# First-batch start of the fused decoder kernel: earlier x and wk loads through a borrowed buffer, decay masks interleaved with the v stages, and moved waits on the weight splits

A Trainium2 kernel in raw Bass, reviewed for correctness before it was run.

## The reference

~~~python
import numpy as np
import jax
import jax.numpy as jnp
def _softmax(x, axis=-1):
    return jax.nn.softmax(x, axis=axis)
def _gelu(x):
    return jax.nn.gelu(x, approximate=True)
def _silu(x):
    return jax.nn.silu(x)
def _sigmoid(x):
    return jax.nn.sigmoid(x)
def _layernorm(x, axis=-1, eps=1e-05):
    m = jnp.mean(x, axis=axis, keepdims=True)
    v = jnp.var(x, axis=axis, keepdims=True)
    return (x - m) / jnp.sqrt(v + eps)
def _scatter_add(tgt, idx, src, axis=0):
    return tgt.at[idx].add(src)
def _segment_sum(src, seg, n):
    return jax.ops.segment_sum(src, seg, n)
kernel_name = 'mk_decoder_postln_d1_seqx_r4_445c36'
def setup_inputs(seed: int=0):
    np.random.seed(seed)
    _w = jnp.asarray
    def _rec_inputs():
        import jax
        import jax.numpy as jnp
        _rk = jax.random.key(seed)
        x = 7.22e-05 + 1 * jax.random.normal(jax.random.fold_in(_rk, 1), (4, 512, 512), jnp.float32)
        _lenS = 512 - jax.random.randint(jax.random.fold_in(_rk, 7), (4,), 0, max(1, 512 // 4) + 1, jnp.int32)
        _lenS2 = 512 - jax.random.randint(jax.random.fold_in(_rk, 8), (4,), 0, max(1, 512 // 4) + 1, jnp.int32)
        _ctx_1024P = jax.random.normal(jax.random.fold_in(_rk, 11), (4, 16, 256), jnp.float32)
        _ctx_1024c = jax.random.dirichlet(jax.random.fold_in(_rk, 511), 0.3 * jnp.ones((16,), jnp.float32), (4, 512))
        _ctx_1024t = jnp.einsum('bsk,bkd->bsd', _ctx_1024c, _ctx_1024P)
        _ctx_1024t = _ctx_1024t * jax.lax.rsqrt(jnp.mean(jnp.square(_ctx_1024t)) + 1e-12) * 0.953939
        ctx_1024 = 2.81802e-05 + 1.00001 * (_ctx_1024t + 0.3 * jax.random.normal(jax.random.fold_in(_rk, 611), (4, 512, 256), jnp.float32))
        return (x, ctx_1024)
    x, ctx_1024 = _rec_inputs()
    def _L0_attn_setup():
        import jax, jax.numpy as jnp
        import numpy as np
        EPS = 1e-05
        CHUNK = 128
        def lightning_attn(q, k, v, ld, chunk=CHUNK):
            b, n, h, d = q.shape
            nc = n // chunk
            idx = jnp.arange(chunk)
            diff = idx[:, None] - idx[None, :]
            mask = diff >= 0
            D = jnp.exp(ld[:, None, None] * jnp.where(mask, diff, 0)) * mask
            q_decay = jnp.exp(ld[None, :] * (idx + 1)[:, None])
            k_decay = jnp.exp(ld[None, :] * (chunk - 1 - idx)[:, None])
            chunk_decay = jnp.exp(ld * chunk)
            qc = jnp.moveaxis(q.reshape(b, nc, chunk, h, d), 1, 0)
            kc = jnp.moveaxis(k.reshape(b, nc, chunk, h, d), 1, 0)
            vc = jnp.moveaxis(v.reshape(b, nc, chunk, h, d), 1, 0)
            def step(S, inp):
                qb, kb, vb = inp
                scores = jnp.einsum('bchd,bshd->bhcs', qb, kb) * D[None]
                o_intra = jnp.einsum('bhcs,bshd->bchd', scores, vb)
                o_inter = jnp.einsum('bchd,bhde->bche', qb, S) * q_decay[None, :, :, None]
                S_new = chunk_decay[None, :, None, None] * S + jnp.einsum('bshd,bshe->bhde', kb * k_decay[None, :, :, None], vb)
                return (S_new, o_intra + o_inter)
            S0 = jnp.zeros((b, h, d, d), dtype=q.dtype)
            S_final, oc = jax.lax.scan(step, S0, (qc, kc, vc))
            out = jnp.moveaxis(oc, 0, 1).reshape(b, n, h, d)
            return (out, S_final)
        def group_rmsnorm_fused_gate(o, gate, w, num_heads):
            b, n, d = o.shape
            hd = d // num_heads
            o = o * jax.nn.sigmoid(gate)
            og = o.reshape(b, n, num_heads, hd)
            og = og * jax.lax.rsqrt(jnp.mean(og * og, axis=-1, keepdims=True) + EPS)
            return og.reshape(b, n, d) * w
        key = jax.random.key(seed)
        ks = jax.random.split(key, 10)
        B, N, D, H = (2, 1024, 512, 16)
        HD = D // H
        s = 1.0 / np.sqrt(D)
        x = jax.random.normal(ks[0], (B, N, D), dtype=jnp.float32)
        log_decay = -jax.random.uniform(ks[1], (H,), dtype=jnp.float32, minval=0.01, maxval=1.0)
        Wq = jax.random.normal(ks[2], (D, D), dtype=jnp.float32) * s
        Wk = jax.random.normal(ks[3], (D, D), dtype=jnp.float32) * s
        Wv = jax.random.normal(ks[4], (D, D), dtype=jnp.float32) * s
        Wo = jax.random.normal(ks[5], (D, D), dtype=jnp.float32) * s
        Wg1 = jax.random.normal(ks[6], (D, HD), dtype=jnp.float32) * s
        Wg2 = jax.random.normal(ks[7], (HD, D), dtype=jnp.float32) / np.sqrt(HD)
        norm_w = jnp.ones((D,), dtype=jnp.float32)
        return {'x': x, 'log_decay': log_decay, 'Wq': Wq, 'Wk': Wk, 'Wv': Wv, 'Wo': Wo, 'Wg1': Wg1, 'Wg2': Wg2, 'norm_w': norm_w}
    _L0_attn_all = _L0_attn_setup()
    _L0_attn_in = {k: v for k, v in _L0_attn_all.items() if k in ('log_decay', 'Wq', 'Wk', 'Wv', 'Wo', 'Wg1', 'Wg2', 'norm_w')}
    del _L0_attn_all
    def _L0_xattn_setup():
        import jax, jax.numpy as jnp
        import numpy as np
        key = jax.random.key(seed)
        ks = jax.random.split(key, 6)
        B, L, N, C, D = (8, 128, 512, 256, 128)
        return {'teacher_logits': jax.random.normal(ks[0], (B, L, N), dtype=jnp.float32), 'teacher_features': jax.random.normal(ks[1], (B, N, C), dtype=jnp.float32), 'Wq': jax.random.normal(ks[2], (D, C), dtype=jnp.float32) * (1.0 / np.sqrt(C)), 'bq': jnp.zeros((D,), dtype=jnp.float32), 'Wk': jax.random.normal(ks[3], (D, C), dtype=jnp.float32) * (1.0 / np.sqrt(C)), 'bk': jnp.zeros((D,), dtype=jnp.float32)}
    _L0_xattn_all = _L0_xattn_setup()
    _L0_xattn_in = {k: v for k, v in _L0_xattn_all.items() if k in ('Wq', 'bq', 'Wk', 'bk')}
    del _L0_xattn_all
    def _L0_ffn_setup():
        import jax, jax.numpy as jnp
        import numpy as np
        B, S, H, I = (1, 64, 512, 1536)
        def _quantized_matmul(x, w, scale):
            wq = w.astype(jnp.float8_e4m3fn).astype(x.dtype)
            y = jnp.einsum('bsi,io->bso', x, wq)
            return y * scale
        key = jax.random.key(seed)
        ks = jax.random.split(key, 7)
        return {'x': jax.random.normal(ks[0], (B, S, H), dtype=jnp.float32), 'gate_w': jax.random.normal(ks[1], (H, I), dtype=jnp.float32) * 0.02, 'up_w': jax.random.normal(ks[2], (H, I), dtype=jnp.float32) * 0.02, 'down_w': jax.random.normal(ks[3], (I, H), dtype=jnp.float32) * 0.02, 'gate_scale': jax.random.uniform(ks[4], (I,), dtype=jnp.float32, minval=0.5, maxval=1.5), 'up_scale': jax.random.uniform(ks[5], (I,), dtype=jnp.float32, minval=0.5, maxval=1.5), 'down_scale': jax.random.uniform(ks[6], (H,), dtype=jnp.float32, minval=0.5, maxval=1.5)}
    _L0_ffn_all = _L0_ffn_setup()
    _L0_ffn_in = {k: v for k, v in _L0_ffn_all.items() if k in ('gate_w', 'up_w', 'down_w', 'gate_scale', 'up_scale', 'down_scale')}
    del _L0_ffn_all
    return {'x': x, 'ctx_1024': ctx_1024, 'L0_attn_log_decay': _L0_attn_in['log_decay'], 'L0_attn_Wq': _L0_attn_in['Wq'], 'L0_attn_Wk': _L0_attn_in['Wk'], 'L0_attn_Wv': _L0_attn_in['Wv'], 'L0_attn_Wo': _L0_attn_in['Wo'], 'L0_attn_Wg1': _L0_attn_in['Wg1'], 'L0_attn_Wg2': _L0_attn_in['Wg2'], 'L0_attn_norm_w': _L0_attn_in['norm_w'], 'L0_xattn_Wq': _L0_xattn_in['Wq'], 'L0_xattn_bq': _L0_xattn_in['bq'], 'L0_xattn_Wk': _L0_xattn_in['Wk'], 'L0_xattn_bk': _L0_xattn_in['bk'], 'L0_ffn_gate_w': _L0_ffn_in['gate_w'], 'L0_ffn_up_w': _L0_ffn_in['up_w'], 'L0_ffn_down_w': _L0_ffn_in['down_w'], 'L0_ffn_gate_scale': _L0_ffn_in['gate_scale'], 'L0_ffn_up_scale': _L0_ffn_in['up_scale'], 'L0_ffn_down_scale': _L0_ffn_in['down_scale']}
def reference(x, ctx_1024, L0_attn_log_decay, L0_attn_Wq, L0_attn_Wk, L0_attn_Wv, L0_attn_Wo, L0_attn_Wg1, L0_attn_Wg2, L0_attn_norm_w, L0_xattn_Wq, L0_xattn_bq, L0_xattn_Wk, L0_xattn_bk, L0_ffn_gate_w, L0_ffn_up_w, L0_ffn_down_w, L0_ffn_gate_scale, L0_ffn_up_scale, L0_ffn_down_scale):
    import jax
    import jax.numpy as jnp
    def _L0_attn_ref(x, log_decay, Wq, Wk, Wv, Wo, Wg1, Wg2, norm_w):
        import jax, jax.numpy as jnp
        import numpy as np
        EPS = 1e-05
        CHUNK = 128
        def lightning_attn(q, k, v, ld, chunk=CHUNK):
            b, n, h, d = q.shape
            nc = n // chunk
            idx = jnp.arange(chunk)
            diff = idx[:, None] - idx[None, :]
            mask = diff >= 0
            D = jnp.exp(ld[:, None, None] * jnp.where(mask, diff, 0)) * mask
            q_decay = jnp.exp(ld[None, :] * (idx + 1)[:, None])
            k_decay = jnp.exp(ld[None, :] * (chunk - 1 - idx)[:, None])
            chunk_decay = jnp.exp(ld * chunk)
            qc = jnp.moveaxis(q.reshape(b, nc, chunk, h, d), 1, 0)
            kc = jnp.moveaxis(k.reshape(b, nc, chunk, h, d), 1, 0)
            vc = jnp.moveaxis(v.reshape(b, nc, chunk, h, d), 1, 0)
            def step(S, inp):
                qb, kb, vb = inp
                scores = jnp.einsum('bchd,bshd->bhcs', qb, kb) * D[None]
                o_intra = jnp.einsum('bhcs,bshd->bchd', scores, vb)
                o_inter = jnp.einsum('bchd,bhde->bche', qb, S) * q_decay[None, :, :, None]
                S_new = chunk_decay[None, :, None, None] * S + jnp.einsum('bshd,bshe->bhde', kb * k_decay[None, :, :, None], vb)
                return (S_new, o_intra + o_inter)
            S0 = jnp.zeros((b, h, d, d), dtype=q.dtype)
            S_final, oc = jax.lax.scan(step, S0, (qc, kc, vc))
            out = jnp.moveaxis(oc, 0, 1).reshape(b, n, h, d)
            return (out, S_final)
        def group_rmsnorm_fused_gate(o, gate, w, num_heads):
            b, n, d = o.shape
            hd = d // num_heads
            o = o * jax.nn.sigmoid(gate)
            og = o.reshape(b, n, num_heads, hd)
            og = og * jax.lax.rsqrt(jnp.mean(og * og, axis=-1, keepdims=True) + EPS)
            return og.reshape(b, n, d) * w
        b, n, d = x.shape
        H = log_decay.shape[0]
        hd = d // H
        q = jax.nn.silu(jnp.einsum('bnd,de->bne', x, Wq).reshape(b, n, H, hd))
        k = jax.nn.silu(jnp.einsum('bnd,de->bne', x, Wk).reshape(b, n, H, hd))
        v = jax.nn.silu(jnp.einsum('bnd,de->bne', x, Wv).reshape(b, n, H, hd))
        o, _ = lightning_attn(q, k, v, log_decay)
        o = o.reshape(b, n, d)
        gate = jnp.einsum('bnk,kd->bnd', jnp.einsum('bnd,dk->bnk', x, Wg1), Wg2)
        o = group_rmsnorm_fused_gate(o, gate, norm_w, H)
        return jnp.einsum('bnd,de->bne', o, Wo)
    def _L0_xattn_ref(teacher_logits, teacher_features, Wq, bq, Wk, bk):
        import jax, jax.numpy as jnp
        import numpy as np
        query = jnp.einsum('bnc,dc->bnd', teacher_features, Wq) + bq
        key = jnp.einsum('bnc,dc->bnd', teacher_features, Wk) + bk
        energy = jnp.einsum('bnd,bmd->bnm', query, key)
        attention = jax.nn.softmax(energy, axis=-1)
        x_m = jnp.einsum('bln,bmn->blm', teacher_logits, attention)
        return x_m
    def _L0_ffn_ref(x, gate_w, up_w, down_w, gate_scale, up_scale, down_scale):
        import jax, jax.numpy as jnp
        import numpy as np
        B, S, H, I = (1, 64, 512, 1536)
        def _quantized_matmul(x, w, scale):
            wq = w.astype(jnp.float8_e4m3fn).astype(x.dtype)
            y = jnp.einsum('bsi,io->bso', x, wq)
            return y * scale
        gate = jax.nn.silu(_quantized_matmul(x, gate_w, gate_scale))
        up = _quantized_matmul(x, up_w, up_scale)
        fuse = gate * up
        return _quantized_matmul(fuse, down_w, down_scale)
    x = _layernorm(x + _L0_attn_ref(x, L0_attn_log_decay, L0_attn_Wq, L0_attn_Wk, L0_attn_Wv, L0_attn_Wo, L0_attn_Wg1, L0_attn_Wg2, L0_attn_norm_w), axis=-1)
    x = _layernorm(x + _L0_xattn_ref(x, ctx_1024, L0_xattn_Wq, L0_xattn_bq, L0_xattn_Wk, L0_xattn_bk), axis=-1)
    x = _layernorm(x + _L0_ffn_ref(x, L0_ffn_gate_w, L0_ffn_up_w, L0_ffn_down_w, L0_ffn_gate_scale, L0_ffn_up_scale, L0_ffn_down_scale), axis=-1)
    return x
_drawn_inputs = setup_inputs
def setup_inputs(seed=0):
    import zlib
    import numpy as np
    out = dict(_drawn_inputs(seed))
    spreads = {'L0_attn_norm_w': (1.0, 0.2), 'L0_xattn_bq': (0.0, 0.1), 'L0_xattn_bk': (0.0, 0.1)}
    factors = {}
    for name, (base, spread) in spreads.items():
        noise = np.random.default_rng([zlib.crc32(name.encode()), seed]).standard_normal(out[name].shape)
        drawn = base * np.exp(spread * noise) if base else spread * noise
        out[name] = jnp.asarray(drawn.astype(out[name].dtype))
    for name, factor in factors.items():
        out[name] = (out[name] * factor).astype(out[name].dtype)
    return out
~~~

## The kernel before

This version passed the check below.

Parts that the change does not touch are left out, as marked.

~~~python
from contextlib import ExitStack
import concourse.bass as bass
from concourse import mybir
F32 = mybir.dt.float32
F32R = mybir.dt.float32r
F16 = mybir.dt.float16
BF16 = mybir.dt.bfloat16
U32 = mybir.dt.uint32
I32 = mybir.dt.int32
ALU = mybir.AluOpType
ACT = mybir.ActivationFunctionType
AX_X = mybir.AxisListType.X
P = 128
B, N, D = 4, 512, 512
H, HD = 16, 32
C = N // P
K = D // P
G = K
J = P // HD
CTX = 256
KC = CTX // P
FF = 1536
FT = FF // P
EPS = 1e-5
X2_SCALE = 1024.0
FUSE_TOP = 2.0 ** 15
GROUP_SCALE = HD * 256.0
PA_USES = C + C + 2 * G
B5_USES = 1 + 3 * G
XP_USES = 24
PREP = 9
def f32v(ap):
    return ap.bitcast(F32)
def build(nc, x, ctx_in, ld, wq, wk, wv, wo, wg1, wg2, nw, xwq, xbq, xwk, xbk,
# ... lines 35 to 37 left out
    x1_dram = nc.dram_tensor("x1_scratch", (B * C, P, D), F32, kind="Internal").ap()
# ... lines 39 to 42 left out
    with ExitStack() as top:
        def sem(name):
            return top.enter_context(nc.semaphore(name))
        def sb(name, shape, dt=F32, stack=top):
            return stack.enter_context(nc.sbuf_tensor(name, shape, dt))
        bank = [top.enter_context(nc.psum_tensor(f"bank{i}", [P, 512], F32)) for i in range(8)]
# ... lines 49 to 56 left out
        with ExitStack() as ph:
# ... lines 58 to 118 left out
            diff_i = osq[:, 0, :].bitcast(I32)
            diff = osq[:, 1, :]
            ramp_i = qd[:, 0, :].bitcast(I32)
            ramp = qd[:, 1, :]
            wq_loaded, wk_loaded, wv_loaded, wo_loaded = (
                sem("wq_loaded"), sem("wk_loaded"), sem("wv_loaded"), sem("wo_loaded"))
            small_loaded = sem("small_loaded")
            g1raw_loaded, g2raw_loaded, ld_loaded = sem("g1raw_loaded"), sem("g2raw_loaded"), sem("ld_loaded")
            const_done, iota_done, tables_done, masks_exp = (
                sem("const_done"), sem("iota_done"), sem("tables_done"), sem("masks_exp"))
            masks_done, ramps_done, wo_scaled = sem("masks_done"), sem("ramps_done"), sem("wo_scaled")
            wqk_hi_done, wqk_lo_done, wvo_hi_done, wg_hi_done, wlo_done = (
                sem("wqk_hi_done"), sem("wqk_lo_done"), sem("wvo_hi_done"), sem("wg_hi_done"), sem("wlo_done"))
            ident_zero, blocks_step, ldn_done, qb_zero = (
                sem("ident_zero"), sem("blocks_step"), sem("ldn_done"), sem("qb_zero"))
            xin_loaded = [sem(f"xin{i}_loaded") for i in range(2)]
            y_loaded = [sem(f"y{i}_loaded") for i in range(2)]
            x1_stored = [sem(f"x1_{i}_stored") for i in range(2)]
            raw_loaded = [sem(f"raw{i}_loaded") for i in range(2)]
            magic_exp, magic_ready, raw_added, prep_done = (
                sem("magic_exp"), sem("magic_ready"), sem("raw_added"), sem("prep_done"))
            pa_ps, pa_done, xth_done, tanh_done = sem("pa_ps"), sem("pa_done"), sem("xth_done"), sem("tanh_done")
            b5_ps, b5_done, g1h_done = sem("b5_ps"), sem("b5_done"), sem("g1h_done")
            qhi_done, q_split, khi_done, k_split = sem("qhi_done"), sem("q_split"), sem("khi_done"), sem("k_split")
            kd_ready, qd_ready = sem("kd_ready"), sem("qd_ready")
            sc_ps, probs_done, pv_done, og_done = sem("sc_ps"), sem("probs_done"), sem("pv_done"), sem("og_done")
            state_step, state_ready = sem("state_step"), sem("state_ready")
            sq_ready, ss_ready = sem("sq_ready"), sem("ss_ready")
            ss_scaled, rs_ready, ogn_ready = sem("ss_scaled"), sem("rs_ready"), sem("ogn_ready")
            ot_ps, oth_done, ot_done, wo_ps, y_done = (
                sem("ot_ps"), sem("oth_done"), sem("ot_done"), sem("wo_ps"), sem("y_done"))
            mv_ready, var_ready, rstd_ready, x1_ready = (
                sem("mv_ready"), sem("var_ready"), sem("rstd_ready"), sem("x1_ready"))
            V0 = C + 2
            def pa_use(name, i):
                if name == "v":
                    return V0 + i
                return (C if i == 0 else V0 + C + 2 * (i - 1)) + (name == "k")
            def pa_result(b, n):
                return PA_USES * (b + 1) + n + 1
            def pa_free(b, n):
# ... lines 160 to 169 left out
            def heads(b, nb):
                st = []
                for g in range(G):
# ... lines 173 to 178 left out
                    if g < G - 1:
                        st += [("q", b, g + 1, (b, g, 0)), ("gate", b, g), ("k", b, g + 1, (b, g, 1)),
                               ("values", b, g, 2), ("values", b, g, 3), ("gated", b, g)]
                    elif nb is not None:
                        st += [("x", nb, 0), ("x", nb, 1), ("values", b, g, 0), ("x", nb, 2), ("x", nb, 3),
                               ("gate", b, g), ("q", nb, 0, (b, g, 1)), ("prep", b, 2 * g + 2),
                               ("k", nb, 0, (b, g, 2)), ("values", b, g, 3), ("gated", b, g)]
                return st
            def outputs_and_values(b, nb):
                outs = [] if b is None else [
                    [], [("turned", b, 0)], [("out", b, 0), ("turned", b, 1)],
                    [("out", b, 1), ("turned", b, 2)], [("out", b, 2), ("turned", b, 3)], [("out", b, 3), ("end", b)]]
                ins = [] if nb is None else [
                    [("g1", nb)], [("v", nb, 0), ("prep", nb, 0), ("v", nb, 1)], [("v", nb, 2)], [("v", nb, 3)],
                    [("scores", nb, 0, 0)], [("k_turned", nb, 0)]]
                st = [] if b is None else [("norm", b, G - 1)]
                for i in range(6):
                    st += (ins[i] if ins else []) + (outs[i] if outs else [])
                return st
            def first_batch_start():
                return [("setup", 0, 0), ("x", 0, 0), ("x", 0, 1), ("x", 0, 2), ("x", 0, 3), ("setup", 0, 1),
                        ("q", 0, 0, None), ("k", 0, 0, None), ("setup", 0, 2), ("v", 0, 0), ("prep", 0, 0), ("v", 0, 1),
                        ("v", 0, 2), ("v", 0, 3), ("g1", 0), ("scores", 0, 0, 0), ("k_turned", 0, 0)]
            def last_batch():
                b, g = B - 1, G - 1
                st = heads(b, None)
                loads = st.index(("k", b, g, (b, g - 1, 1))) + 1
                return st[:loads] + [("X", "loads")] + st[loads:] + [
                    ("X", "weights"), ("values", b, g, 0), ("X", "ctx"), ("values", b, g, 1), ("gate", b, g),
                    ("X", "qk"), ("values", b, g, 2), ("prep", b, 2 * g + 2), ("values", b, g, 3),
                    ("X", "en", 0, 1), ("gated", b, g), ("norm", b, g), ("X", "x1t", 0, 1), ("X", "en", 2, 3),
                    ("X", "x1t", 2, 3), ("X", "at", 0, 1), ("turned", b, 0), ("X", "at", 2, 3), ("out", b, 0),
                    ("X", "squares", 0),
                    ("turned", b, 1), ("X", "xm", 0), ("out", b, 1), ("X", "squares", 1),
                    ("turned", b, 2), ("X", "xm", 1), ("out", b, 2), ("X", "squares", 2),
                    ("turned", b, 3), ("X", "xm", 2), ("out", b, 3), ("end", b), ("X", "squares", 3),
                    ("X", "xm", 3), ("X", "norms"), ("X", "x2t", 0, 1), ("X", "x2t", 2, 3), ("X", "scales")]
            def run(eng, stage, x_stage, inner_tile, down_tile):
# ... lines 217 to 239 left out
        with ExitStack() as ph:
# ... lines 241 to 286 left out
            SQ = 2 * 3 * K
            SQ_ACT, SQ_DVE = 4, 14
# ... lines 289 to 297 left out
            HIGHS = ([CT + k for k in range(KC)] + [QK, QK + 1] + [x1t_use(t) for t in range(C)]
# ... lines 299 to 309 left out
            X_STAGES = [[], [], [("ctx",)], [("qk",)], [("en", 0, 1), ("x1t", 0, 1)], [("en", 2, 3), ("x1t", 2, 3)],
# ... lines 311 to 326 left out
            def sync_phase2(sp):
                def first_loads():
                    sp.wait_ge(pa_ps, PA_USES * (B + 1))
                    sp.dma_start(xw_raw[:, 0, :], xwq).then_inc(xw_loaded, 16)
                    sp.dma_start(xw_raw[:, 1, :], xwk).then_inc(xw_loaded, 16)
# ... lines 332 to 401 left out
            def scalar_phase2(act):
                def high(b, n, dst, src, **kw):
                    act.wait_ge(xp_ps, xp_result(b, n))
                    nc.scalar.activation(dst, src, **kw).then_inc(xhi_done, 1)
                def blocks(b, n):
                    return xp(b, n)[:].rearrange("p (k c) -> p k c", k=K)
                def x_stage(b, st):
                    if st[0] == "weights":
                        act.wait_ge(xw_ps, 1)
                        for i in range(2):
                            nc.scalar.activation(xw_hi[:, i, :, :],
                                                 bank[0][:, i * CTX:(i + 1) * CTX].rearrange("p (k c) -> p k c", k=KC),
                                                 ACT.Copy, scale=(-1.0, 1.0)[i]).then_inc(xwh_done, 1)
                    elif st[0] == "squares":
                        act.wait_ge(og_done, 1 + B * G)
# ... lines 417 to 446 left out
                def fuse_high(i, f):
                    act.wait_ge(gu_done, 2 + i * FT + f + 1)
                    nc.scalar.activation(fu_hi[:, f, :], fu[:, f % 2, :], ACT.Copy).then_inc(fhi_done, 1)
                def inner_tile(i, f):
                    if f == 0:
# ... lines 452 to 462 left out
            def tensor_phase2(pe):
# ... lines 464 to 479 left out
                def three(out_, a_hi, a_lo, b_hi, b_lo, ks):
# ... lines 481 to 484 left out
                    return mm
                def turn(b, n, src, ks):
                    pe.wait_ge(xp_done, xp_free(b, n))
                    for k in ks:
# ... lines 489 to 562 left out
            def vector_phase2(dve):
# ... lines 564 to 578 left out
                def finish_scales():
# ... lines 580 to 588 left out
                    for f in range(1, FT, 2):
                        nc.vector.tensor_scalar(wdn[:, f, :], wdn[:, f, :], back[:, f:f + 1], None, ALU.mult
                                                ).then_inc(wdn_done, 1)
                def low(b, n, dst, hi, src, scale=None, bias=None):
                    dve.wait_ge(xhi_done, xhi(b, n))
                    if scale is None and bias is None:
# ... lines 595 to 708 left out
                    if t >= 1:
                        stats3(i, t - 1)
                    if t >= 2:
                        norm3(i, t - 2)
                    if t == C - 1:
                        stats3(i, t)
                        norm3(i, t - 1)
                        norm3(i, t)
                return x_stage, inner_tile, down_tile
        with nc.Block() as block:
            @block.sync
            def _(sp):
                sp.dma_start(wq_raw, wq.rearrange("(k p) n -> p k n", p=P)).then_inc(wq_loaded, 16)
                def load_x(b, t):
                    sp.dma_start(xin[:, t % 2, :], x_t[b * C + t]).then_inc(xin_loaded[t % 2], 16)
                def load_raw(b, r):
                    n = b * PREP + r
                    if r < 6:
                        src = (gate_t, up_t)[r // 3][b, :, (r % 3) * 512:(r % 3 + 1) * 512]
                    else:
                        src = down_t[b * 3 + (r - 6)]
                    sp.wait_ge(prep_done, n + 1 if r == 0 else n)
                    sp.dma_start(raw[:, r % 2, :], src).then_inc(raw_loaded[r % 2], 16)
                def load_y(b, c):
                    sp.wait_ge(x1_stored[c % 2], 32 * b + 16 * (c // 2) + 16)
                    sp.dma_start(y[:, c % 2, :], x_t[b * C + c]).then_inc(y_loaded[c % 2], 16)
                def store_x1(b, c):
                    sp.wait_ge(x1_ready, b * C + c + 1)
                    sp.dma_start(x1_dram[b * C + c], y[:, c % 2, :]).then_inc(x1_stored[c % 2], 16)
                def stage(name, b, *a):
                    if name == "x":
                        t = a[0]
                        if isinstance(b, int) and t < 2:
                            load_x(b, t)
                        if t >= 2:
                            sp.wait_ge(pa_ps, pa_result(b, t - 2))
                            load_x(b, t)
                        if isinstance(b, int) and t == 3:
                            sp.dma_start(wk_raw, wk.rearrange("(k p) n -> p k n", p=P)).then_inc(wk_loaded, 16)
                            load_raw(b, 0)
                            load_raw(b, 1)
                    elif name == "prep":
                        if a[0] + 2 < PREP:
                            load_raw(b, a[0] + 2)
                        elif a[0] == PREP - 1 and not isinstance(b, int):
                            load_raw(b + 1, 0)
                            load_raw(b + 1, 1)
                    elif name == "scores" and a == (0, 1):
                        if not isinstance(b, int):
                            for t in range(2):
                                sp.wait_ge(pa_ps, pa_result(b, t + 2))
                                load_x(b + 1, t)
                    elif name == "scores" and a == (G - 1, 0):
                        sp.wait_ge(wlo_done, K + 3)
                        load_y(b, 0)
                        load_y(b, 1)
                    elif name == "out" and a[0] >= 1:
                        store_x1(b, a[0] - 1)
                        if a[0] + 1 < C:
# ... lines 768 to 772 left out
            def _(pool):
                def set_up(part):
                    if part == 0:
                        nc.gpsimd.memset(ident[:], 0.0).then_inc(ident_zero, 1)
                        nc.gpsimd.iota(diff_i, pattern=[[1, P]], base=0, channel_multiplier=-1).then_inc(iota_done, 1)
                        nc.gpsimd.iota(ramp_i, pattern=[[1, P]], base=0, channel_multiplier=0).then_inc(iota_done, 1)
# ... lines 779 to 797 left out
                    elif part == 1:
                        for k in range(K):
                            pool.wait_ge(wvo_hi_done, k + 1)
                            nc.gpsimd.tensor_tensor(w_lo["wv"][:, k, :], wv_raw[:, k, :], f32v(w_hi["wv"][:, k, :]),
                                                    ALU.subtract).then_inc(wlo_done, 1)
                        pool.wait_ge(tables_done, 1)
                    elif part == 2:
                        pool.wait_ge(wg_hi_done, 2)
                        nc.gpsimd.tensor_tensor(wg1_lo[:], g1raw, f32v(wg1_hi[:]), ALU.subtract).then_inc(wlo_done, 1)
                        for r in (2, 3):
                            pool.wait_ge(wlo_done, K + r - 1)
                            q = slice(r * HD, (r + 1) * HD)
                            nc.gpsimd.tensor_tensor(wg2_st[q, :], g2raw[q, :], f32v(wg2_st[q, :]), ALU.subtract
                                                    ).then_inc(wlo_done, 1)
                        pool.wait_ge(wlo_done, K + 3)
                        for h in range(H):
                            pool.wait_ge(masks_exp, h + 1)
                            dh = decay[:, h // J, h % J, :]
                            nc.gpsimd.affine_select(out=dh, in_=dh, compare_op=ALU.is_ge,
                                                    fill=0.0, base=0, pattern=[[1, P]], channel_multiplier=-1
                                                    ).then_inc(masks_done, 1)
                        for k in range(K):
                            pool.wait_ge(wvo_hi_done, K + k + 1)
                            nc.gpsimd.tensor_tensor(w_lo["wo"][:, k, :], wo_raw[:, k, :], f32v(w_hi["wo"][:, k, :]),
                                                    ALU.subtract).then_inc(wlo_done, 1)
                def stage(name, b, *a):
                    if name == "setup":
# ... lines 825 to 874 left out
            def _(act):
                def set_up(part):
                    if part == 0:
                        act.dma_start(ldb[:], ld.rearrange("(a h) -> a h", a=1).to_broadcast([P, H])
                                      ).then_inc(ld_loaded, 16)
                        for j in range(J):
                            act.dma_start(ldp[j * HD:(j + 1) * HD, :],
                                         ld.rearrange("(g j) -> j g", j=J)[j:j + 1, :].to_broadcast([HD, G]),
                                         allow_slow_non_contiguous=True).then_inc(ld_loaded, 16)
                        act.dma_start(wv_raw, wv.rearrange("(k p) n -> p k n", p=P)).then_inc(wv_loaded, 16)
                        act.dma_start(nw_p[:], nw.rearrange("(k p) -> p k", p=P), allow_slow_non_contiguous=True
                                      ).then_inc(small_loaded, 16)
                        for r in range(4):
                            act.dma_start(g1raw[:, :, r * HD:(r + 1) * HD], wg1.rearrange("(k p) c -> p k c", p=P)
                                          ).then_inc(g1raw_loaded, 16)
                            act.dma_start(g2raw[r * HD:(r + 1) * HD, :], wg2).then_inc(g2raw_loaded, 16)
                        act.dma_start(wo_raw, wo.rearrange("(k p) n -> p k n", p=P)).then_inc(wo_loaded, 16)
                    elif part == 1:
                        act.wait_ge(wv_loaded, 16)
                        for k in range(K):
                            nc.scalar.activation(w_hi["wv"][:, k, :], wv_raw[:, k, :], ACT.Copy).then_inc(wvo_hi_done, 1)
                        act.wait_ge(ramps_done, 2)
                        act.wait_ge(ldn_done, 2)
                        for g in range(G):
                            nc.scalar.activation(qdec[:, g, :], ramp, ACT.Exp, scale=ldp[:, g:g + 1],
                                                 bias=ldp[:, g:g + 1])
                            mm = nc.scalar.activation(kdec[:, g, :], ramp, ACT.Exp, scale=ldn[:, g:g + 1],
                                                      bias=ld127[:, g:g + 1])
                        mm.then_inc(tables_done, 1)
                    elif part == 2:
                        act.wait_ge(ramps_done, 2)
                        act.wait_ge(ld_loaded, 16 * (1 + J))
                        for h in range(H):
                            nc.scalar.activation(decay[:, h // J, h % J, :], diff, ACT.Exp, scale=ldb[:, h:h + 1]
                                                 ).then_inc(masks_exp, 1)
                        act.wait_ge(wo_scaled, K)
                        for k in range(K):
                            nc.scalar.activation(w_hi["wo"][:, k, :], wo_raw[:, k, :], ACT.Copy).then_inc(wvo_hi_done, 1)
                def stage(name, b, *a):
                    if name == "setup":
                        set_up(a[0])
                        return
                    if name == "x":
                        t = a[0]
                        act.wait_ge(pa_ps, pa_result(b, t))
                        nc.scalar.activation(xt_hi[:, :, t * P:(t + 1) * P],
                                             bank[t % 2][:].rearrange("p (k c) -> p k c", k=K), ACT.Copy
                                             ).then_inc(xth_done, 1)
                    elif name in ("q", "k", "v"):
                        n = pa_use(name, a[0])
                        m = b * G + a[0] + 1
                        dst = {"q": qf[:], "k": kf[:], "v": v[:, a[0], :]}[name]
                        act.wait_ge(pa_ps, pa_result(b, n))
                        if name == "q" and (a[0] > 0 or not isinstance(b, int)):
                            act.wait_ge(q_split, m - 1)
                            act.wait_ge(qd_ready, m - 1)
                        if name == "k" and (a[0] > 0 or not isinstance(b, int)):
                            act.wait_ge(k_split, m - 1)
                            act.wait_ge(kd_ready, m - 1)
                        nc.scalar.activation(dst, bank[n % 2][:], ACT.Tanh, scale=0.5).then_inc(tanh_done, 1)
                        if name == "q":
                            act.wait_ge(pa_done, pa_read(b, n))
# ... lines 937 to 943 left out
                        elif name == "k":
                            act.wait_ge(pa_done, pa_read(b, n))
                            nc.scalar.activation(kt_hi[:], kf[:], ACT.Copy).then_inc(khi_done, 1)
                    elif name == "g1":
                        act.wait_ge(b5_ps, b5_result(b, G1))
                        nc.scalar.activation(g1_st[:], bank[5][:], ACT.Copy).then_inc(g1h_done, 1)
                    elif name == "gated":
                        n = b * G + a[0] + 1
# ... lines 952 to 954 left out
                    elif name == "k_turned":
                        n = 3 * a[0] + KN
                        act.wait_ge(b5_ps, b5_result(b, n))
                        nc.scalar.activation(kn[:], bank[5][:, 0:(C - 1) * P].rearrange("p (c s) -> p c s", c=C - 1),
                                             ACT.Copy).then_inc(b5_done, 1)
                    elif name == "gate":
                        n = 3 * a[0] + GA
# ... lines 962 to 971 left out
            def _(pe):
# ... lines 973 to 980 left out
                def value(b, g, c, j):
                    if c >= 1 and j == 0:
                        nc.tensor.matmul(bank[4][:, c * P:(c + 1) * P], qd[:, c - 1, :], state_bd[:, c - 1, :, :],
                                         start=False, stop=False, skip_group_check=True)
                    cols = slice((g * J + j) * HD, (g * J + j + 1) * HD)
                    mm = nc.tensor.matmul(bank[4][:, c * P + j * HD:c * P + (j + 1) * HD], probs[:, c, j, :],
                                          v[:, c, cols], start=(c + j == 0), stop=(c == C - 1 and j == J - 1),
                                          skip_group_check=True)
                    if j == J - 1:
                        mm.then_inc(pv_done, 1)
                def stage(name, b, *a):
                    first_batch = isinstance(b, int) and b == 0
                    if name == "x":
                        t = a[0]
                        if first_batch and t == 0:
                            pe.wait_ge(const_done, 1)
                        pe.wait_ge(xin_loaded[t % 2], 32 * b + 16 * (t // 2 + 1))
                        pe.wait_ge(pa_done, pa_free(b, t))
                        for k in range(K):
                            mm = nc.tensor.transpose(bank[t % 2][:, k * P:(k + 1) * P],
                                                     xin[:, t % 2, k * P:(k + 1) * P], ident[:])
                        mm.then_inc(pa_ps, 1)
                    elif name in ("q", "k"):
                        g = a[0]
                        n = pa_use(name, g)
                        if name == "q" and g == 0:
                            pe.wait_ge(pa_done, pa_read(b, C - 1))
                        if first_batch and g == 0:
                            pe.wait_ge(wqk_lo_done, K if name == "q" else 2 * K)
                        pe.wait_ge(pa_done, pa_free(b, n))
                        between = a[1]
                        if between:
                            values_wait(*between)
                        for k in range(K):
                            for i, (wt, xt) in enumerate(((w_hi, xt_hi), (w_hi, xt_lo), (w_lo, xt_hi))):
                                mm = nc.tensor.matmul(bank[n % 2][:], wt["w" + name][:, k, g * P:(g + 1) * P],
                                                      xt[:, k, :], start=(k + i == 0), stop=(k == K - 1 and i == 2))
                            if k == K - 1:
                                mm.then_inc(pa_ps, 1)
                            if between:
                                value(*between, k)
                    elif name == "v":
                        t = a[0]
                        n = V0 + t
                        if first_batch and t == 0:
                            pe.wait_ge(wlo_done, K)
                        pe.wait_ge(pa_done, pa_free(b, n))
                        for k in range(K):
                            for i, (xt, wt) in enumerate(((xt_hi, w_hi), (xt_hi, w_lo), (xt_lo, w_hi))):
                                mm = nc.tensor.matmul(bank[n % 2][:], xt[:, k, t * P:(t + 1) * P], wt["wv"][:, k, :],
                                                      start=(k + i == 0), stop=(k == K - 1 and i == 2))
                        mm.then_inc(pa_ps, 1)
                    elif name == "g1":
                        if first_batch:
                            pe.wait_ge(wlo_done, K + 3)
                        pe.wait_ge(b5_done, b5_free(b, G1))
                        for k in range(K):
# ... lines 1038 to 1095 left out
                    elif name == "out":
                        c = a[0]
                        if first_batch or not isinstance(b, int):
                            pe.wait_ge(wlo_done, 2 * K + 3)
                        pe.wait_ge(ot_done, 1 + b * C + c + 1)
                        pe.wait_ge(y_done, b * C + c + 1)
# ... lines 1102 to 1108 left out
            def _(dve):
                def in_two_parts(i, w, w_raw):
                    for k in range(K):
                        nc.vector.tensor_copy(w_hi[w][:, k, :], w_raw[:, k, :]).then_inc(wqk_hi_done, 1)
                    for k in range(K):
                        dve.wait_ge(wqk_hi_done, i * K + k + 1)
                        nc.vector.tensor_tensor(w_lo[w][:, k, :], w_raw[:, k, :], f32v(w_hi[w][:, k, :]),
                                                ALU.subtract).then_inc(wqk_lo_done, 1)
                def set_up(part):
                    if part == 0:
                        dve.sem_inc(pa_done, 2)
# ... lines 1120 to 1126 left out
                        dve.wait_ge(iota_done, 2)
                        nc.vector.tensor_scalar(diff, diff_i, 0.0, None, ALU.max).then_inc(ramps_done, 1)
                        nc.vector.tensor_copy(ramp, ramp_i).then_inc(ramps_done, 1)
                        dve.wait_ge(wq_loaded, 16)
                        in_two_parts(0, "wq", wq_raw)
                        dve.wait_ge(ld_loaded, 16 * (1 + J))
                        nc.vector.tensor_scalar(ldn[:], ldp[:], -1.0, None, ALU.mult).then_inc(ldn_done, 1)
                        nc.vector.tensor_scalar(ld127[:], ldp[:], float(P - 1), None, ALU.mult).then_inc(ldn_done, 1)
                    elif part == 1:
                        dve.wait_ge(wk_loaded, 16)
                        in_two_parts(1, "wk", wk_raw)
                    elif part == 2:
# ... lines 1139 to 1144 left out
                        for k in range(K):
                            nc.vector.tensor_scalar(wo_raw[:, k, :], wo_raw[:, k, :], nw_p[:, k:k + 1],
                                                    GROUP_SCALE ** 0.5 / 16, ALU.mult, ALU.mult).then_inc(wo_scaled, 1)
                        dve.wait_ge(tables_done, 1)
                        nc.vector.tensor_copy(cdec[:], qdec[:, :, P - 1:P].to_broadcast([P, G, HD])).then_inc(tables_done, 1)
# ... lines 1150 to 1153 left out
                def stage(name, b, *a):
# ... lines 1155 to 1173 left out
                    elif name in ("q", "k", "v"):
# ... lines 1175 to 1187 left out
                            mm.then_inc(q_split, 1)
                        elif name == "k":
                            dve.wait_ge(khi_done, m)
                            nc.vector.tensor_tensor(kt_lo[:], kf[:], f32v(kt_hi[:]), ALU.subtract
                                                    ).then_inc(k_split, 1)
                    elif name == "g1":
                        dve.wait_ge(g1h_done, b + 1)
                        q = slice(HD, 2 * HD)
                        nc.vector.tensor_tensor(g1_st[q, :], bank[5][q, :], f32v(g1_st[q, :]), ALU.subtract)
                        q = slice(3 * HD, 4 * HD)
                        nc.vector.tensor_tensor(g1_st[q, :], bank[5][q, :], f32v(g1_st[q, :]), ALU.subtract
                                                ).then_inc(b5_done, 1)
                    elif name == "scores":
                        g, w = a
                        if g == 0 and w == 0:
                            dve.wait_ge(wlo_done, 2 * K + 3)
                            dve.wait_ge(masks_done, H)
                            dve.wait_ge(blocks_step, 3)
                            dve.wait_ge(tables_done, 2)
                        for p in range(2):
                            dve.wait_ge(sc_ps, b * 16 + g * 4 + w * 2 + p + 1)
                            dst = probs[:, 2 * w:2 * w + 2, 2 * p:2 * p + 2, :]
                            nc.vector.tensor_tensor(
                                dst, bank[2 + p][:].rearrange("p (c j s) -> p c j s", c=2, j=2),
                                decay[:, g, 2 * p:2 * p + 2, :].unsqueeze(1).to_broadcast([P, 2, 2, P]),
                                ALU.mult).then_inc(probs_done, 1)
                    elif name == "state":
                        g = a[0]
                        n = (b * G + g) * 5
                        dve.wait_ge(b5_ps, b5_result(b, 3 * g + ST))
                        nc.vector.tensor_copy(state[:, 0, :], bank[5][:, 0:HD]).then_inc(state_step, 1)
                        for c in range(1, C - 1):
                            dve.wait_ge(state_step, n + 2 * c - 1)
                            nc.vector.tensor_tensor(state_d[:], state[:, c - 1, :], cdec[:, g, :], ALU.mult
                                                    ).then_inc(state_step, 1)
                            dve.wait_ge(state_step, n + 2 * c)
                            mm = nc.vector.tensor_tensor(state[:, c, :], bank[5][:, c * HD:(c + 1) * HD],
                                                         state_d[:], ALU.add)
                            mm.then_inc(state_step, 1)
                        dve.wait_ge(state_step, n + 5)
                        dve.sem_inc(b5_done, 1)
                        nc.vector.tensor_tensor(
                            state_bd[:], state[:].unsqueeze(2).to_broadcast([P, C - 1, J, HD]),
                            blocks_of_4[:].unsqueeze(1).to_broadcast([P, C - 1, J, HD]), ALU.mult
                            ).then_inc(state_ready, 1)
                    elif name == "gated":
                        g = a[0]
                        dve.wait_ge(b5_done, b5_read(b, 3 * g + GA))
                        dve.wait_ge(pv_done, b * 16 + 4 * g + 4)
                        nc.vector.scalar_tensor_tensor(out=og[:, :, g * P:(g + 1) * P], in0=gt[:], scalar=1.0,
                                                       in1=bank[4][:].rearrange("p (c d) -> p c d", c=C),
                                                       op0=ALU.add, op1=ALU.mult).then_inc(og_done, 1)
                    elif name == "norm":
                        g = a[0]
                        dve.wait_ge(sq_ready, b * G + g + 1)
                        dve.wait_ge(ss_scaled, b * G + g + 1)
                        nc.vector.tensor_reduce(ss[:], osq[:].rearrange("p c (j e) -> p (c j) e", j=J), AX_X,
                                                ALU.add).then_inc(ss_ready, 1)
                    elif name == "turned":
                        c = a[0]
                        dve.wait_ge(oth_done, b * C + c + 1)
                        nc.vector.tensor_tensor(ot_lo[:], bank[6][:].rearrange("p (k c) -> p k c", k=K),
                                                f32v(ot_hi[:]), ALU.subtract).then_inc(ot_done, 1)
# ... lines 1251 to 1266 left out
_INS = ['x', 'ctx_1024', 'L0_attn_log_decay', 'L0_attn_Wq', 'L0_attn_Wk', 'L0_attn_Wv', 'L0_attn_Wo',
# ... lines 1268 to 1270 left out
def kernel(**inputs):
# ... lines 1272 to 1277 left out
    for name in _INS:
        a = _np.ascontiguousarray(inputs[name])
        arrays[f"in_{name}_dram"] = a
        args.append(nc.dram_tensor(f"in_{name}_dram", a.shape, _mybir.dt.from_np(a.dtype), kind="ExternalInput").ap())
    args.append(nc.dram_tensor("out_0_dram", (B, N, D), _mybir.dt.float32, kind="ExternalOutput").ap())
# ... lines 1283 to 1286 left out
~~~

## The change

The change shortens the start of the first batch. All four x tiles and wk are queued on the sync engine at once, with tiles 2 and 3 going into the still idle `raw` buffer, so the transposes need not wait for `xin` to come free. ScalarE computes the sixteen decay masks in groups of four between the v stages, so the v results are not held up behind them. The first score products no longer wait for the low part of Wo, and that wait moves to the first write of `og`.

~~~diff
--- before.py
+++ after.py
@@ -131,8 +131,9 @@
                 sem("wqk_hi_done"), sem("wqk_lo_done"), sem("wvo_hi_done"), sem("wg_hi_done"), sem("wlo_done"))
             ident_zero, blocks_step, ldn_done, qb_zero = (
                 sem("ident_zero"), sem("blocks_step"), sem("ldn_done"), sem("qb_zero"))
             xin_loaded = [sem(f"xin{i}_loaded") for i in range(2)]
+            x23_loaded = [sem(f"x{2 + i}_loaded") for i in range(2)]
             y_loaded = [sem(f"y{i}_loaded") for i in range(2)]
             x1_stored = [sem(f"x1_{i}_stored") for i in range(2)]
             raw_loaded = [sem(f"raw{i}_loaded") for i in range(2)]
             magic_exp, magic_ready, raw_added, prep_done = (
@@ -196,10 +197,11 @@
                     st += (ins[i] if ins else []) + (outs[i] if outs else [])
                 return st
             def first_batch_start():
                 return [("setup", 0, 0), ("x", 0, 0), ("x", 0, 1), ("x", 0, 2), ("x", 0, 3), ("setup", 0, 1),
-                        ("q", 0, 0, None), ("k", 0, 0, None), ("setup", 0, 2), ("v", 0, 0), ("prep", 0, 0), ("v", 0, 1),
-                        ("v", 0, 2), ("v", 0, 3), ("g1", 0), ("scores", 0, 0, 0), ("k_turned", 0, 0)]
+                        ("q", 0, 0, None), ("k", 0, 0, None), ("setup", 0, 2), ("v", 0, 0), ("masks", 0, 0),
+                        ("prep", 0, 0), ("v", 0, 1), ("masks", 0, 1), ("v", 0, 2), ("masks", 0, 2),
+                        ("v", 0, 3), ("masks", 0, 3), ("g1", 0), ("scores", 0, 0, 0), ("k_turned", 0, 0)]
             def last_batch():
                 b, g = B - 1, G - 1
                 st = heads(b, None)
                 loads = st.index(("k", b, g, (b, g - 1, 1))) + 1
@@ -720,8 +722,13 @@
             def _(sp):
                 sp.dma_start(wq_raw, wq.rearrange("(k p) n -> p k n", p=P)).then_inc(wq_loaded, 16)
                 def load_x(b, t):
                     sp.dma_start(xin[:, t % 2, :], x_t[b * C + t]).then_inc(xin_loaded[t % 2], 16)
+                for t in range(2):
+                    load_x(0, t)
+                for t in range(2):
+                    sp.dma_start(raw[:, t, :], x_t[2 + t]).then_inc(x23_loaded[t], 16)
+                sp.dma_start(wk_raw, wk.rearrange("(k p) n -> p k n", p=P)).then_inc(wk_loaded, 16)
                 def load_raw(b, r):
                     n = b * PREP + r
                     if r < 6:
                         src = (gate_t, up_t)[r // 3][b, :, (r % 3) * 512:(r % 3 + 1) * 512]
@@ -737,17 +744,16 @@
                     sp.dma_start(x1_dram[b * C + c], y[:, c % 2, :]).then_inc(x1_stored[c % 2], 16)
                 def stage(name, b, *a):
                     if name == "x":
                         t = a[0]
-                        if isinstance(b, int) and t < 2:
-                            load_x(b, t)
-                        if t >= 2:
+                        if isinstance(b, int):
+                            if t == 3:
+                                sp.wait_ge(pa_ps, pa_result(b, 3))
+                                load_raw(b, 0)
+                                load_raw(b, 1)
+                        elif t >= 2:
                             sp.wait_ge(pa_ps, pa_result(b, t - 2))
                             load_x(b, t)
-                        if isinstance(b, int) and t == 3:
-                            sp.dma_start(wk_raw, wk.rearrange("(k p) n -> p k n", p=P)).then_inc(wk_loaded, 16)
-                            load_raw(b, 0)
-                            load_raw(b, 1)
                     elif name == "prep":
                         if a[0] + 2 < PREP:
                             load_raw(b, a[0] + 2)
                         elif a[0] == PREP - 1 and not isinstance(b, int):
@@ -900,22 +906,26 @@
                                                  bias=ldp[:, g:g + 1])
                             mm = nc.scalar.activation(kdec[:, g, :], ramp, ACT.Exp, scale=ldn[:, g:g + 1],
                                                       bias=ld127[:, g:g + 1])
                         mm.then_inc(tables_done, 1)
-                    elif part == 2:
-                        act.wait_ge(ramps_done, 2)
-                        act.wait_ge(ld_loaded, 16 * (1 + J))
-                        for h in range(H):
-                            nc.scalar.activation(decay[:, h // J, h % J, :], diff, ACT.Exp, scale=ldb[:, h:h + 1]
-                                                 ).then_inc(masks_exp, 1)
-                        act.wait_ge(wo_scaled, K)
-                        for k in range(K):
-                            nc.scalar.activation(w_hi["wo"][:, k, :], wo_raw[:, k, :], ACT.Copy).then_inc(wvo_hi_done, 1)
                 def stage(name, b, *a):
                     if name == "setup":
                         set_up(a[0])
                         return
-                    if name == "x":
+                    if name == "masks":
+                        if a[0] == 0:
+                            act.wait_ge(ramps_done, 2)
+                            act.wait_ge(ld_loaded, 16 * (1 + J))
+                        for j in range(J):
+                            h = a[0] * J + j
+                            nc.scalar.activation(decay[:, a[0], j, :], diff, ACT.Exp, scale=ldb[:, h:h + 1]
+                                                 ).then_inc(masks_exp, 1)
+                        if a[0] == G - 1:
+                            act.wait_ge(wo_scaled, K)
+                            for k in range(K):
+                                nc.scalar.activation(w_hi["wo"][:, k, :], wo_raw[:, k, :], ACT.Copy
+                                                     ).then_inc(wvo_hi_done, 1)
+                    elif name == "x":
                         t = a[0]
                         act.wait_ge(pa_ps, pa_result(b, t))
                         nc.scalar.activation(xt_hi[:, :, t * P:(t + 1) * P],
                                              bank[t % 2][:].rearrange("p (k c) -> p k c", k=K), ACT.Copy
@@ -993,13 +1003,19 @@
                     if name == "x":
                         t = a[0]
                         if first_batch and t == 0:
                             pe.wait_ge(const_done, 1)
-                        pe.wait_ge(xin_loaded[t % 2], 32 * b + 16 * (t // 2 + 1))
+                        src = xin
+                        if first_batch and t >= 2:
+                            src = raw
+                            pe.wait_ge(x23_loaded[t % 2], 16)
+                            pe.sem_inc(xin_loaded[t % 2], 16)
+                        else:
+                            pe.wait_ge(xin_loaded[t % 2], 32 * b + 16 * (t // 2 + 1))
                         pe.wait_ge(pa_done, pa_free(b, t))
                         for k in range(K):
                             mm = nc.tensor.transpose(bank[t % 2][:, k * P:(k + 1) * P],
-                                                     xin[:, t % 2, k * P:(k + 1) * P], ident[:])
+                                                     src[:, t % 2, k * P:(k + 1) * P], ident[:])
                         mm.then_inc(pa_ps, 1)
                     elif name in ("q", "k"):
                         g = a[0]
                         n = pa_use(name, g)
@@ -1199,9 +1215,9 @@
                                                 ).then_inc(b5_done, 1)
                     elif name == "scores":
                         g, w = a
                         if g == 0 and w == 0:
-                            dve.wait_ge(wlo_done, 2 * K + 3)
+                            dve.wait_ge(wlo_done, K)
                             dve.wait_ge(masks_done, H)
                             dve.wait_ge(blocks_step, 3)
                             dve.wait_ge(tables_done, 2)
                         for p in range(2):
@@ -1231,8 +1247,10 @@
                             blocks_of_4[:].unsqueeze(1).to_broadcast([P, C - 1, J, HD]), ALU.mult
                             ).then_inc(state_ready, 1)
                     elif name == "gated":
                         g = a[0]
+                        if g == 0:
+                            dve.wait_ge(wlo_done, 2 * K + 3)
                         dve.wait_ge(b5_done, b5_read(b, 3 * g + GA))
                         dve.wait_ge(pv_done, b * 16 + 4 * g + 4)
                         nc.vector.scalar_tensor_tensor(out=og[:, :, g * P:(g + 1) * P], in0=gt[:], scalar=1.0,
                                                        in1=bank[4][:].rearrange("p (c d) -> p c d", c=C),
~~~

## The check

The check is the build for the chip, then a run in the instruction-level simulator with its race detector on. The run must end, and the outputs must be finite and agree with the reference within bounds. The ways it can end:

A. it passes
B. a data race: two accesses to the same memory (SBUF, PSUM or DRAM) that nothing orders, a PSUM bank conflict among them
C. a semaphore race: a wait that different increments can meet, or an increment or clear that is not ordered with a wait and can change what the wait sees
D. deadlock or hang: instructions wait on each other for ever, whether the build finds the cycle, the simulator stops, or the run times out
E. NaN or inf turns up in an output or on the way
F. wrong values: finite, but they differ from the reference by more than the check allows
G. a read of memory that was never written or still holds another tile's data, or an access out of bounds
H. the build refuses the kernel: no space, an operand or instruction that the hardware rules do not allow, or a check of the builder such as low-precision accumulation
I. the chip stops the program with an error

## The review, before the run

**`raw` as a landing place for x2 and x3.** The writers are the two start-up DMAs, on `x23_loaded[t]`. The reader is PE at t = 2, 3, after `pe.wait_ge(x23_loaded[t % 2], 16)`. The slots match: `raw[:, t, :]` receives `x_t[2 + t]`, and PE reads `src[:, t % 2, ...]`.

The next writer is `load_raw(0, 0)` and `load_raw(0, 1)`, now behind `sp.wait_ge(pa_ps, pa_result(b, 3))`. PE finishes in order, so that value covers the transposes of both tiles. Write-after-read and write-after-write are closed. `raw` takes fp32 weights by an uncast DMA, so its dtype suits the transpose.

**`xin_loaded` counts.** Later batches wait for `32 * b + 16 * (t // 2 + 1)`, so batch 0 must leave 32 on each semaphore. One load gives 16 and `pe.sem_inc(xin_loaded[t % 2], 16)` gives the rest.
- The increment follows PE's own wait for 16, so it cannot satisfy that wait.
- The batch 1 load of tile t waits for `pa_result(0, t + 2)`, which PE raises after the `sem_inc` for the same slot.
- The sequence 16, 32, 48, 64 is therefore totally ordered.
- Software credit of 16 on a DMA semaphore is implied elsewhere: `load_y(0, 0)` waits for `x1_stored` at 16 before any store.

**Sync branches.** Only batch 0 reaches stage `x` with an integer b. The symbolic batches still take `elif t >= 2`, and their tiles 0 and 1 still come from `scores (0, 1)`. No load is lost or doubled.

**Masks and Pool.** Pool's `set_up(2)` still runs before its `prep`, and now stalls until ScalarE reaches `("masks", 0, 3)`. That stage lies behind v3, so a cycle is the main thing to exclude.
- PE v3 needs DVE to have read v1. DVE reaches v1 after its own `set_up(2)` and `prep 0`.
- `prep 0` on DVE needs `raw_loaded`, which needs only the x transposes and the initial `prep_done` credit.
- If DVE waited there for Pool's `raw_added`, the cycle would close. The hidden space before DVE's q branch fits making the magic value only, with the add and subtract on Pool. This is inferred.
- Wv's low part comes from Pool part 1. The wg splits precede the masks in part 2, so PE's `K + 3` wait at g1 is met.
- `wo_scaled` comes from DVE part 2, before v0, so masks 3 can finish.

The order h = 0..15 is kept by `a[0] * J + j`, so `masks_exp >= h + 1` still names the right mask. `wvo_hi_done` still runs K for wv, then K for wo.

**Relaxed wait at `scores`.** `masks_done >= H` already implies `wlo_done >= K + 3` by Pool's order, so only the Wo subtraction loses its ordering here. This matters only if a buffer written between `scores` and `gated` shares memory with `wo_raw`.
- `v` and `decay` cannot share it, because the old version wrote both without that wait.
- `og` is `[P, C, 512]`, the same size as `wo_raw`, and its first write is `gated`, which now waits for `2 * K + 3`.
- That count follows Pool's reads, which follow ScalarE's, so both readers are covered.
- `probs` has the same size. The explicit `K` fits `probs` sharing `wv_raw`.
- PE `out` keeps its own `2 * K + 3`. The `y` loads keep `K + 3`.

**Early wk load.** The old issue point followed `pa_result(0, 1)`, which implied only `const_done` and two transposes, not any Wq split. Overlap with Wq's staging is therefore excluded. Overlap with constant-building scratch is unlikely.

**Other checks.** `diff` in `osq` is overwritten only after `og_done`, which follows all masks. Two more semaphores fit easily. Engines without a `masks` branch appear to skip it. No arithmetic changes, so values should stay the same.

The least trusted place is the `wlo_done` wait at `scores`, because the buffer sharing is out of sight. Next is Pool's longer stall in `set_up(2)`.

A 0.80, B 0.08, C 0.02, D 0.06, E 0.01, F 0.01, G 0.01, H 0.01, I 0.00

Forecast: A.

## The result

The version passed the check.

## Which parts matter

Each of these was run through the same check:

- the change without its part at lines 200 to 724 (from `("q", 0, 0, None), ("k", 0, 0, None), ("setup", 0, 2), ("v", 0, 0), ("`) of the kernel before: deadlocked ("DeadlockException: Deadlock detected! / simulate(): machine quiescent with 29 timeline(s) still parked — deadlock: /   core 0 I-1029: parked on SemWait { wait: SyncWait { sync_type: semaphore, id: 138, ant_name: Some("pa_ps"), wait_mode: sem_ge_imm, wait_value: Some(17), wait_reg: None }, receive_overhead_ns: 8 }")
- the change without its part at lines 741 to 912 (from `if isinstance(b, int) and t < 2:`) of the kernel before: failed with a data race ("RaceCondition: Single-core race (core 0) / WRITE(xin) without proper synchronization with prior op WRITE(xin) that updates xin0_loaded to 16, but this WRITE only waited on xin0_loaded >= 0. Both are SDMA packets (numbered per (queue, engine) ring, over the whole run, in the order their producers registered them): prior is packets on HWDGE queue of SP (qSPDynamicHW) engines 0,1,2,3,4,5,6,7,8,9,10,11,12,13,14,15 (#1 on engine 0); current is packets on HWDGE queue of SP (qSPDynamicHW) engines 0,1,2,3,4,5,6,7,8,9,10,11,12,13,14,15 (#6 on engine 0): same ring")
- the change without its part at lines 917 to 917 (from `if name == "x":`) of the kernel before: deadlocked ("DeadlockException: Deadlock detected! / simulate(): machine quiescent with 41 timeline(s) still parked — deadlock: /   core 0 I-1815: parked on DeviceAcquire { device: Engine { engine: PE, component: WAIT_STAGE }, role: OTHER, parts: DeviceParts { mask: 65535, mode: 0 } }")

## Why

**The x loads have one issuer.** Batch 0's tiles are now queued only by the loops at the top of the sync block, and `stage` skips them for an integer `b`. Two runs show that both halves are needed.

- Without the part at 200 to 724, nothing loads x for batch 0. PE comes first in the chain: at t = 0 it waits for `xin_loaded[0]` at 16, which no DMA raises. The printed wait is `pa_ps` at 17, which is `pa_result(0, 0) = 16*1 + 0 + 1`, the first tile's transposes. That run also drops the `masks` stages, so it does not test them separately.
- Without the part at 741 to 912, the old `load_x(b, t)` runs again. The tool names #1 and #6 on the ring. Counting from 0, wq is #0, x0 #1, x1 #2, the two `raw` loads #3 and #4, wk #5, and the second x0 #6. Two writes to `xin` then stand with nothing between them.

**`xin_loaded` still counts 32 per batch.** Slot 0 gets 16 from the load of x0 and 16 from `pe.sem_inc(xin_loaded[t % 2], 16)` at t = 2. Batch 1 waits for 48 at t = 0 and 64 at t = 2. The increment follows PE's own wait for 16. The next load into the slot waits for `pa_result(0, 2) = 19`, which PE raises after the increment. Without the credit, batch 1's first load would leave 32 against a wait for 48, and the load of tile 2 waits on that very tile: a hang (not run).

**`raw` is free when the weights arrive.** `sp.wait_ge(pa_ps, pa_result(b, 3))` is 20, raised by the last transpose of tile 3, so both slots have been read. With `pa_result(b, 2)`, `load_raw(0, 1)` could overwrite slot 1 while tile 3 was being transposed (not run). The separate `x23_loaded` keeps the `raw_loaded` counts as they were.

**The masks are all produced and close no cycle.** Four groups of four give `h` = 0 to 15 in Pool's order. Pool in `set_up(2)` waits for 16 `masks_exp`, and the last four come after v3 on ScalarE. The passing run shows that v3 does not depend on Pool getting past that point. With line 917 left as it was, ScalarE has no branch for `masks`. Then `masks_exp` never rises, `masks_done` never reaches `H`, and the run deadlocked. Its printed line names only an instruction waiting to enter PE's wait stage; the chain back to the masks is read from the code.

**The moved `wlo_done` wait.** Pool raises it to 4, then 7 before the masks, then 11 after Wo's split. `masks_done >= H` already implies 7, so `scores` gives up only Wo's last four steps. The wait for `2 * K + 3` now stands before the first write of `og`.

**Not settled.** No run varies the two `wlo_done` waits, the PE branch alone or the credit alone. The buffer declarations are left out, so which tensor shares space with `wo_raw` is not shown. The early wk load rests on the clean race-detector run.

## On a chip

The pass says nothing about the time gained: the Trainium skill's page on DMA bandwidth and descriptors states that all DMAs share the same 16 engines and interleave, so whether queueing wk behind the four x tiles really shortens the start must be measured. No chip run is shown.

## The review in hindsight

The forecast was right. Two steps decided it. The first was the count on `xin_loaded`: "The sequence 16, 32, 48, 64 is therefore totally ordered", which follows from PE's program order and from the `pa_result` waits before the later loads, `pa_result(0, t + 2)` for 48 and `pa_result(1, t)` for 64. The second was the search for a cycle through Pool's stall, traced from masks 3 back through v3, v1 and `prep 0`.

One link there lay in lines left out, and the review marked it "This is inferred"; the pass agrees with it. Its sentence "No load is lost or doubled" is supported from both sides: one reverted part loses the loads and deadlocks, another doubles the write to `xin` and races.

It named the `wlo_done` wait at `scores` as least trusted. That was a fair choice, since the sharing with `wo_raw` is out of sight, and no run varies that wait. Its guess that `probs` shares `wv_raw` remains unproved. No real flaw shows.

## What to carry to other kernels

When a load moves to an earlier place, check that the old issue point is gone and that exactly one remains: here none gave a deadlock, and two gave a write race on the same buffer. When work moves into a new named stage, check that the schedule and the engine that does the work both know the name, since an engine without the branch never raised the semaphore others waited for. When a tile lands in a borrowed buffer, give it its own semaphore, as the Trainium skill's DMA page advises for each slot in flight, check that the buffer's own next load waits until the tile has been read, and recount the semaphore it no longer raises.
